# A change to a kernel

A Trainium2 kernel in raw Bass. Each change is traced through the code before it is run; then its result is given, and at the end why.

## The inputs

From the reference program:

~~~python
kernel_name = 'mk_seq_preln_d2_jaxref_r4_53f6dd'
~~~

The reference program's inputs, by name, type and shape:

~~~text
L0_attn_x: float32 [4, 1024, 256]
L0_attn_ln_w: float32 [256]
L0_attn_ln_b: float32 [256]
L0_attn_Wi: float32 [64, 256]
L0_attn_bi: float32 [64]
L0_attn_Wf: float32 [64, 256]
L0_attn_bf: float32 [64]
L0_attn_Wz: float32 [64, 256]
L0_attn_bz: float32 [64]
L0_attn_Wo: float32 [64, 256]
L0_attn_bo: float32 [64]
L0_attn_Wp: float32 [256, 64]
L0_attn_bp: float32 [256]
L0_ffn_w12: float32 [8, 1024, 256]
L0_ffn_w3: float32 [8, 256, 512]
L0_ffn_gate_w: float32 [8, 256]
L1_attn_Q: float32 [64, 256, 16]
L1_attn_K: float32 [64, 256, 16]
L1_attn_V: float32 [64, 256, 16]
L1_attn_W: float32 [256, 64, 16]
L1_ffn_gate_w: bfloat16 [32, 256]
L1_ffn_bias: float32 [32]
L1_ffn_W1: bfloat16 [32, 256, 128]
L1_ffn_W3: bfloat16 [32, 256, 128]
L1_ffn_W2: bfloat16 [32, 128, 256]
L1_ffn_sw1: bfloat16 [128, 256]
L1_ffn_sw3: bfloat16 [128, 256]
L1_ffn_sw2: bfloat16 [256, 128]
~~~

## The kernel

This version passes the check below. Parts that the changes do not touch are left out, as marked.

~~~python
from contextlib import ExitStack
import concourse.bass as bass
from concourse import mybir
F32 = mybir.dt.float32
F32R = mybir.dt.float32r
BF16 = mybir.dt.bfloat16
I32 = mybir.dt.int32
U32 = mybir.dt.uint32
ALU = mybir.AluOpType
ACT = mybir.ActivationFunctionType
AX_X = mybir.AxisListType.X
P = 128
# ... lines 13 to 25 left out
    def done(self, ins):
        ins.then_inc(self.sem, 1)
        self.n += 1
# ... lines 29 to 31 left out
def network(nc, x_in, a_params, w12T, w3T, gate0T, wqkT, wvT, woT, swT, bias1, ewT, out):
    B, S, D = x_in.shape
    T = B * S
    NT = T // P
    KD = D // P
    E0 = gate0T.shape[2]
# ... lines 38 to 44 left out
    G = 4
    GT = G * P
    NG = T // GT
# ... lines 48 to 53 left out
    QT = S // P
# ... lines 55 to 69 left out
    with ExitStack() as ctx:
# ... lines 71 to 81 left out
        tokens = sb("tokens", [P, NT, 1], U32)
# ... lines 83 to 87 left out
        means = sb("means", [P, NT])
        variances = sb("variances", [P, NT])
        rstds = sb("rstds", [P, NT])
        rstds_tmp = sb("rstds_tmp", [P, NT])
        shifts = sb("shifts", [P, NT])
# ... lines 93 to 106 left out
        X = place("X", [P, NT, D])
# ... lines 108 to 112 left out
        PS = ctx.enter_context(nc.psum_tensor("PS", [P, 8, 512], F32))
# ... lines 114 to 144 left out
        a_stat = place("a_stat", [P, 2 * QT, 6])
        a_mv = place("a_mv", [P, 2 * QT, 2])
# ... lines 147 to 151 left out
        SCAT0 = 16 * NT * K0 // RBUF
# ... lines 153 to 286 left out
        d_acc = place("d_acc", [P, NT, D])
# ... lines 288 to 291 left out
        d_acc1 = place("d_acc1", [P, NT, D])
# ... lines 293 to 298 left out
        s_dve = sem("dve_steps")
# ... lines 300 to 316 left out
        s_x1 = sem("x1_ready")
# ... lines 318 to 323 left out
        s_bxn = sem("b_xn_ready")
        s_btp = sem("b_xn_transposed")
        s_bxT = sem("b_xT_ready")
        s_bsc = sem("b_scores_ready")
# ... lines 328 to 330 left out
        s_bpre = sem("b_prefix_ready")
# ... lines 332 to 350 left out
        s_xs = sem("x1_stored")
# ... lines 352 to 421 left out
        def tile_of(t, n):
            return X[:, bass.ds(t + n, 1), :].rearrange("p a d -> p (a d)")
# ... lines 424 to 437 left out
        def collect_moments(dve, st, t, n, stat, mv):
            st.sync()
            dve.memset(rtmp[:, :], 0.0)
            for q in range(n):
                st.done(dve.bn_aggr(mv[:, q, :], stat[:, q, :]))
            st.sync()
            st.done(dve.tensor_copy(means[:, bass.ds(t, n)], mv[:, 0:n, 0]))
            st.done(dve.tensor_copy(variances[:, bass.ds(t, n)], mv[:, 0:n, 1]))
            st.sync()
        def all_rstds(dve, st, t=0, n=NT):
            v = variances[:, bass.ds(t, n)]
            st.done(dve.tensor_scalar(v, v, 1.0, EPS, ALU.mult, ALU.add))
            st.sync()
            rsqrt(dve, st, v, rstds[:, bass.ds(t, n)], rstds_tmp[:, bass.ds(t, n)])
        def apply_norm(dve, t, rows, xn_ready):
            for q in range(G):
                dve.tensor_scalar(rows[:, q, :], tile_of(t, q), means[:, bass.ds(t + q, 1)], rstds[:, bass.ds(t + q, 1)],
# ... lines 455 to 524 left out
        GP = 2 * S // GT
# ... lines 526 to 529 left out
        def _(sp):
# ... lines 531 to 533 left out
            for c in range(GP, NG):
                sp.dma_start(X[:, c * G:(c + 1) * G, :], x_tiles[:, c * G:(c + 1) * G, :]).then_inc(s_x[c], 16)
            sp.dma_start(b_gwT[:, :, :], gate0T).then_inc(s_gwv, 16)
            def store_x1(g):
                sp.wait_ge(s_x1, (g + 1) * G)
                sp.dma_start(acc0[g * GT:(g + 1) * GT, :].rearrange("(q p) d -> p q d", p=P), X[:, g * G:(g + 1) * G, :]).then_inc(s_xs, 16)
# ... lines 540 to 546 left out
            for g in range(GP):
# ... lines 548 to 551 left out
            with sp.Fori(0, NT + C1 // P) as r:
                sp.dma_start(acc[1][bass.ds(r * P, P), :], zeros[:, :]).then_inc(s_dax, 16)
            for r in range(NT, NT + C1 // P):
                sp.dma_start(acc[0][r * P:(r + 1) * P, :], zeros[:, :]).then_inc(s_dax, 16)
            sp.dma_start(acc0[T:T + P, :], zeros[:, :]).then_inc(s_xs, 16)
            for g in range(GP, NG):
# ... lines 558 to 681 left out
            for n in range(2):
                sp.wait_ge(s_scat[n], SCAT0 + 16 * NT * K1 // 2)
# ... lines 684 to 697 left out
        def _(pool):
# ... lines 699 to 707 left out
            st.done(pool.iota(tokens[:, :, 0], pattern=[[P, NT]], base=0, channel_multiplier=1))
# ... lines 709 to 725 left out
            for n in range(NT):
                pool.wait_ge(s_axn, n + 1)
                t = n // (2 * QT) * (2 * QT) + SCAN_GROUPS[n // (2 * QT)][n // G % GP] * G + n % G
                pool.tensor_tensor(tile_of(0, t), tile_of(0, t), a_bp, ALU.add).then_inc(s_abp, 1)
            def low_weights(k, e):
                pool.wait_ge(s_wh, (1 - k) * E0 + (e + 1))
                cols = slice(e * 2 * H0, (e + 1) * 2 * H0)
                pool.tensor_tensor(b_w12l[:, k, cols], b_w12T[:, k, cols], b_w12h[k][:, cols].bitcast(F32), ALU.subtract).then_inc(s_wpl, 1)
# ... lines 734 to 744 left out
            for e in range(LO_DVE, E0):
                low_weights(0, e)
            pool.wait_ge(s_xs, 16 * (NG + 1))
# ... lines 748 to 834 left out
            def add_rows(e, half, q):
                j = q % 2
                if not (isinstance(half, int) and half == 0):
                    pool.wait_ge(s_dyst[j], half * 32)
# ... lines 839 to 843 left out
            pool.wait_ge(s_dax, 16 * (NT + 2 * (C1 // P) + ZERO_PARTS))
# ... lines 845 to 850 left out
        def _(act):
# ... lines 852 to 858 left out
            def make_rows(p, i):
# ... lines 860 to 864 left out
                if p * GP + i >= 2:
                    act.wait_ge(s_atp, p * GP + (i - 1))
                for q in range(G):
                    n = g * G + q
                    m = i * G + q
                    act.activation(a_rows[i % 2][:, q, :], tile_of(p * (2 * QT), n), ACT.Identity, bias=a_shift[p][:, m:m + 1],
                                   scale=a_rstd[p][:, m:m + 1]).then_inc(s_axn, 1)
            def take_gate_xT(p, i):
                g = SCAN_GROUPS[p][i]
                act.wait_ge(s_atp, p * GP + (i + 1))
# ... lines 875 to 878 left out
                                   bias=a_lnb[:, k:k + 1], scale=a_lnw[:, k:k + 1]).then_inc(s_axT, 1)
            def take_gates(p, *places):
                for i in places:
                    n = GATES[p][i]
                    g, c = n // 2, n % 2
                    act.wait_ge(s_agate, p * 8 + (i + 1))
                    dst = (a_lf[p], a_li[p], a_z, a_o)[g]
                    fn = (ACT.Identity, ACT.Identity, ACT.Tanh, ACT.Tanh)[g]
                    act.activation(dst[:, c * 512:(c + 1) * 512], PS[:, i % (4, 2)[p], :], fn,
                                   bias=a_hbo[:, 0:1] if g == 3 else a_bias[:, g:g + 1], scale=0.5 if g == 3 else 1.0).then_inc(s_agev, 1)
            def scan_exps(p, n):
                act.wait_ge(s_ascan, p * 3 + (n + 1))
                m = (a_fs, a_is, a_c[p])[n]
                act.activation(m[:, :], m[:, :], (ACT.Exp, ACT.Exp, ACT.Tanh)[n]).then_inc(s_aexp, 1)
            def take_xT(g):
                act.wait_ge(s_btp, g + 1)
                act.activation(b_xT[g % 2][:, :, :].rearrange("p k t -> p (k t)"),
                               PS[:, 6:8, :].rearrange("p a n -> p (a n)"), ACT.Copy).then_inc(s_bxT, 1)
            def router_exp(g):
                act.wait_ge(s_bgap, g + 1)
                act.activation(b_ex[:, :], b_gap[:, :], ACT.Exp).then_inc(s_bex, 1)
            def high_weights(k, half):
                act.wait_ge(s_bw, 16 * E0 * KD)
                for e in range(half * E0 // 2, (half + 1) * E0 // 2):
                    cols = slice(e * 2 * H0, (e + 1) * 2 * H0)
                    act.activation(b_w12h[k][:, cols], b_w12T[:, k, cols], ACT.Copy).then_inc(s_wh, 1)
            make_rows(0, 0)
            make_rows(0, 1)
            take_gate_xT(0, 0)
            take_gate_xT(0, 1)
            make_rows(0, 2)
            make_rows(0, 3)
            take_gate_xT(0, 2)
            take_gates(0, 0)
            take_gate_xT(0, 3)
            take_gates(0, *range(1, 6))
            scan_exps(0, 0)
            take_gates(0, 6)
            scan_exps(0, 1)
            take_gates(0, 7)
            make_rows(1, 0)
            make_rows(1, 1)
            scan_exps(0, 2)
            take_gate_xT(1, 0)
            make_rows(1, 2)
            take_gate_xT(1, 1)
            make_rows(1, 3)
            take_gate_xT(1, 2)
            take_gate_xT(1, 3)
            take_gates(1, 0, 1, 2, 3)
            take_xT(0)
            scan_exps(1, 0)
            scan_exps(1, 1)
            act.wait_ge(s_ah, 1)
            take_gates(1, 4, 5)
            router_exp(0)
# ... lines 935 to 951 stand in the diff
                act.wait_ge(s_btt, n + 3)
                act.activation(b_tT[0][:, j, :, :].rearrange("p k t -> p (k t)"), PS[:, 4, 0:D], ACT.Copy).then_inc(s_btT, 1)
            def tanh_half(n, j):
                act.wait_ge(s_bh1, n + 1)
                act.activation(b_sg[:, j, :], PS[:, 2 * j, :], ACT.Tanh, scale=0.5).then_inc(s_bsg, 1)
            def take_hidden(n, j):
                act.wait_ge(s_bht, n + 1)
                act.activation(b_hT[0][:, :, :].rearrange("p k t -> p (k t)"), PS[:, 5, :], ACT.Copy).then_inc(s_bhT, 1)
            def high_second(n):
                e = act.value_load(b_tei[0:1, bass.ds(n, 1)], min_val=0, max_val=E0 - 1)
                if not (isinstance(n, int) and n == 0):
                    act.wait_ge(s_by, n)
                act.activation(b_w3[0][:, :, :], b_w3T[:, :, bass.ds(e * D, D)], ACT.Copy).then_inc(s_w3h, 1)
            def take_y(n, r):
                act.wait_ge(s_by, n + 1)
                act.wait_ge(s_btk, n + 3)
                if not (isinstance(n, int) and n < BY):
                    act.wait_ge(s_bst, n * 16 - 16 * (BY - 1))
                act.sem_inc(s_pass, 1)
                act.activation(b_y[:, r, :], PS[:, 6 + r % 2, 0:D], ACT.Identity, bias=zeros[:, 0:1],
                               scale=b_wt[:, r:r + 1]).then_inc(s_bye, 1)
            def tile_step(n, r):
                tanh_half(n, r % 2)
                take_hidden(n - 1, 1 - r % 2)
                if not (isinstance(n, int) and n == TILES0 - 1):
                    take_rows(n + 1, 1 - r % 2)
                high_second(n)
                take_y(n - 1, (r - 1) % BY)
            act.wait_ge(s_bplan, 2)
            act.wait_ge(s_bw3, 16 * KH)
            take_rows(0, 0)
            tanh_half(0, 0)
            take_rows(1, 1)
            high_second(0)
            for n in range(1, BY + 1):
                tile_step(n, n % BY)
                if n <= ZERO_PARTS:
                    part = T // ZERO_PARTS
                    act.dma_start(acc[0][(n - 1) * part:n * part, :].rearrange("(q p) d -> p q d", p=P),
                                  zeros[:, :].rearrange("p (a d) -> p a d", a=1).broadcast_to([P, part // P, D])).then_inc(s_dax, 16)
            with act.Fori(0, TILES0 // BY - 2) as i:
                for r in range(1, BY + 1):
                    tile_step(i * BY + (BY + r), r % BY)
            for n in range((TILES0 // BY - 1) * BY + 1, TILES0):
                tile_step(n, n % BY)
            take_hidden(TILES0 - 1, (TILES0 - 1) % 2)
            take_y(TILES0 - 1, (TILES0 - 1) % BY)
            finish_stage(act, 1)
            for m in c_q2 + c_k2:
                st.done(act.activation(m[DQ:P, :], zeros[DQ:P, 0:1].broadcast_to([P - DQ, S]), ACT.Copy))
            st.sync()
            act.wait_ge(s_cset, 1)
            act.sem_inc(s_cset, 1)
            def high_qk(H, nth, h):
                act.wait_ge(s_cw[h], nth * 16 + 16)
                act.activation(c_st[h][0][:, :, :], c_stf[h][:, :, :], ACT.Copy).then_inc(s_wh, 1)
# ... lines 1008 to 1011 left out
            def make_xn(batch, g):
# ... lines 1013 to 1016 left out
                for q in range(G):
                    t = batch * QT + (g * G + q)
                    act.activation(xn[g][:, q, :], tile_of(t, 0), ACT.Identity, bias=shifts[:, bass.ds(t, 1)],
                                   scale=rstds[:, bass.ds(t, 1)]).then_inc(s_cxn, 1)
            def rows_of(b, g, n):
                act.wait_ge(s_stat, b + 6)
                if not (isinstance(g, int) and g < 2):
                    act.wait_ge(s_scat[n], g * (8 * G * K1) + (SCAT0 - 8 * n * G * K1))
                act.sem_inc(s_pass, 1)
                for q in range(G):
                    t = g * G + q
                    act.activation(r_rows[n][:, q, 0:D], tile_of(t, 0), ACT.Identity, bias=shifts[:, bass.ds(t, 1)],
                                   scale=rstds[:, bass.ds(t, 1)]).then_inc(s_dxn, 1)
            def last_rows(n):
# ... lines 1031 to 1033 left out
                for q in range(G):
                    t = (NG - 2 + n) * G + q
                    act.activation(r_rows[n][:, q, 0:D], tile_of(t, 0), ACT.Identity, bias=shifts[:, t:t + 1],
                                   scale=rstds[:, t:t + 1]).then_inc(s_dxn, 1)
            def take_xT(batch, g, table):
                for k in range(KD):
                    act.wait_ge(s_ctp, batch * (KD * S // GT) + (g * KD + k + 1))
                    act.activation(c_xT[0][:, k, g * GT:(g + 1) * GT], PS[:, TURN_BANK[table[f"X{g * KD + k}"][0]], :], ACT.Copy).then_inc(s_cxh, 1)
# ... lines 1042 to 1088 left out
            def head_exps(b, hp, h, nxt, route, tables):
# ... lines 1090 to 1103 left out
                if fetch:
                    take_xT(b + 1, 0, table)
# ... lines 1106 to 1113 left out
                if fetch:
                    take_xT(b + 1, 1, table)
# ... lines 1116 to 1119 left out
                for n, a in enumerate(ROUTE_AT * route):
                    if hd == a:
                        rows_of(b, b * 2 + (n - 2), n)
# ... lines 1123 to 1160 left out
            take_xT(0, 0, first_turns())
# ... lines 1162 to 1167 left out
            take_xT(0, 1, first_turns())
# ... lines 1169 to 1218 left out
            def take_y(e, half, q, reused=True):
                act.wait_ge(s_dey, e + (EBUF + 1))
                act.wait_ge(s_dgt, e * 2 + (2 * EBUF + 2))
                if reused:
                    act.wait_ge(s_dyst[q % 2], half * 32 - 32)
# ... lines 1224 to 1254 left out
                act.dma_start(out_rows[g * GT:(g + 1) * GT, :].rearrange("(q p) d -> p q d", p=P), X[:, g * G:(g + 1) * G, :]).then_inc(s_out, 16)
        @block.vector
        def _(dve):
            st = Steps(dve, s_dve)
            st.done(dve.memset(a_m[:, 0:1], 0.0))
            def x_statistics(p, first, last):
                part = slice(first * G, last * G)
                for i in range(first, last):
                    g = SCAN_GROUPS[p][i]
                    dve.wait_ge(s_x[p * GP + g], 16)
                    for q in range(G):
                        st.done(dve.bn_stats(a_xstat[:, i * G + q, :], tile_of(p * (2 * QT), g * G + q)))
                st.sync()
                dve.memset(rtmp[:, :], 0.0)
                for n in range(first * G, last * G):
                    st.done(dve.bn_aggr(a_xmv[:, n, :], a_xstat[:, n, :]))
                st.sync()
                st.done(dve.tensor_scalar(a_var[:, part], a_xmv[:, part, 1], 1.0 + EPS, EPS * EPS, ALU.mult, ALU.add))
                st.sync()
                rsqrt(dve, st, a_var[:, part], a_rstd[p][:, part], a_tmp[:, part])
                st.done(dve.scalar_tensor_tensor(a_shift[p][:, part], a_xmv[:, part, 0], -1.0, a_rstd[p][:, part], ALU.mult, ALU.mult))
                st.sync()
                dve.sem_inc(s_stat, 1)
            def scan_states(p):
                lf, li = a_lf[p], a_li[p]
                dve.wait_ge(s_agev, p * 8 + (3, 2)[p])
                st.done(dve.tensor_scalar(lf[:, :], lf[:, :], -20.0, 20.0, ALU.max, ALU.min))
                dve.wait_ge(s_agev, p * 8 + 4)
                st.done(dve.tensor_scalar(li[:, :], li[:, :], -20.0, 20.0, ALU.max, ALU.min))
                st.sync()
                st.done(dve.tensor_tensor_scan(a_m[:, 1:], lf[:, :], li[:, :], 0.0, ALU.add, ALU.max))
                st.sync()
                st.done(dve.tensor_tensor(a_fs[:, :], a_m[:, 0:S], lf[:, :], ALU.add))
                st.sync()
                st.done(dve.tensor_tensor(a_fs[:, :], a_fs[:, :], a_m[:, 1:], ALU.subtract))
                st.sync()
                dve.sem_inc(s_ascan, 1)
                st.done(dve.tensor_tensor(a_is[:, :], li[:, :], a_m[:, 1:], ALU.subtract))
                st.sync()
                dve.sem_inc(s_ascan, 1)
            def scan_cells(p):
                dve.wait_ge(s_agev, p * 8 + 6)
                dve.wait_ge(s_aexp, p * 3 + 2)
                st.done(dve.tensor_tensor(a_is[:, :], a_is[:, :], a_z[:, :], ALU.mult))
                st.sync()
                st.done(dve.tensor_tensor_scan(a_c[p][:, :], a_fs[:, :], a_is[:, :], 0.0, ALU.mult, ALU.add))
                st.sync()
                dve.sem_inc(s_ascan, 1)
            def make_h(p):
                dve.wait_ge(s_agev, p * 8 + 8)
                dve.wait_ge(s_aexp, p * 3 + 3)
                st.done(dve.scalar_tensor_tensor(a_h[p][:, :], a_o[:, :], 1.0, a_c[p][:, :], ALU.add, ALU.mult))
                st.sync()
                dve.sem_inc(s_ah, 1)
            def add_projections(p, tiles):
                for n in tiles:
                    dve.wait_ge(s_abp, p * (2 * QT) + (n + 1) if p else 2 * QT)
# ... lines 1312 to 1318 stand in the diff
                dve.wait_ge(s_x1, p * (2 * QT) + 2 * QT)
# ... lines 1320 to 1325 stand in the diff
                dve.tensor_tensor(b_w12l[:, k, cols], b_w12T[:, k, cols], b_w12h[k][:, cols].bitcast(F32), ALU.subtract).then_inc(s_wdl, 1)
            def rows_of(g):
                if g >= RBUF:
                    dve.wait_ge(s_bxnf, g - RBUF + 1)
                apply_norm(dve, g * G, b_rows[g % RBUF][:, :, 0:D], s_bxn)
            idx = b_idx[:, :, 0].rearrange("p (g k) -> p g k", g=G)
            def choose_pair(g):
                n = g % RBUF
                dve.wait_ge(s_bsc, g + 1)
                st.done(dve.tensor_copy(b_s8[:, :, :].rearrange("p g e -> p (g e)"), PS[:, 2 + g % 2, 0:G * E0]))
                st.sync()
                dve.memset(rtmp[:, :], 0.0)
                for q in range(G):
                    st.done(dve.max(b_top[:, q, :], b_s8[:, q, :]))
                st.sync()
                dve.memset(rtmp[:, :], 0.0)
                for q in range(G):
                    st.done(dve.max_index(b_ix[:, q, :], b_top[:, q, :], b_s8[:, q, :]))
                st.done(dve.tensor_tensor(b_gap[:, :], b_top[:, :, 1], b_top[:, :, 0], ALU.subtract))
                st.sync()
                dve.sem_inc(s_bgap, 1)
                st.done(dve.tensor_copy(idx, b_ix[:, :, 0:K0]))
                st.sync()
                st.done(dve.tensor_tensor(b_oh[:, :, :, :].rearrange("p g k e -> p (g k) e"),
                                          iota[:, 0:E0].rearrange("p (a e) -> p a e", a=1).broadcast_to([P, G * K0, E0]),
                                          b_idx[:, :, :].broadcast_to([P, G * K0, E0]), ALU.is_equal))
                st.done(dve.tensor_copy(b_rows[n][:, :, FIRST:FIRST + 1], idx[:, :, 0:1]))
                st.done(dve.tensor_copy(b_rows[n][:, :, TOK:TOK + 1].bitcast(U32), tokens[:, g * G:(g + 1) * G, :]))
                st.sync()
                st.done(dve.tensor_tensor(b_ohs[:, :, :], b_oh[:, :, 0, :], b_oh[:, :, 1, :], ALU.add))
                st.sync()
                dve.sem_inc(s_boh, 1)
            def place_pair(g):
                n = g % RBUF
                st.done(dve.tensor_reduce(b_gsum[:, :], b_ohs[:, :, :].rearrange("p g e -> p e g"), AX_X, ALU.add))
                dve.wait_ge(s_bex, g + 1)
                st.done(dve.tensor_scalar(b_den[:, :], b_ex[:, :], 1.0, None, ALU.add))
                st.sync()
                st.done(dve.reciprocal(b_den[:, :], b_den[:, :]))
                st.sync()
                st.done(dve.tensor_tensor(b_rows[n][:, :, SECOND], b_den[:, :], b_ex[:, :], ALU.mult))
                st.sync()
                st.done(dve.tensor_tensor(b_rows[n][:, :, GAP], b_den[:, :], b_rows[n][:, :, SECOND], ALU.subtract))
                dve.wait_ge(s_bpre, g + 1)
                pre = PS[:, 2 + g % 2, 256:256 + G * E0].rearrange("p (g e) -> p g e", g=G)
                for k in range(K0):
                    st.done(dve.tensor_tensor(b_tmp[:, :, k, :], b_oh[:, :, k, :], pre, ALU.mult))
                st.sync()
                dve.sem_inc(s_bpr, 1)
                st.done(dve.tensor_tensor(b_sum[:, :], b_sum[:, :], b_gsum[:, :], ALU.add))
                st.done(dve.tensor_reduce(b_pos[:, :, :].rearrange("p g k -> p (g k)"),
                                          b_tmp[:, :, :, :].rearrange("p g k e -> p (g k) e"), AX_X, ALU.add))
                st.sync()
                st.done(dve.scalar_tensor_tensor(b_slot[n][:, :, :], idx, float(REGION), b_pos[:, :, :], ALU.mult, ALU.add))
                st.sync()
                dve.sem_inc(s_bslot, 1)
            st.done(dve.memset(b_sum[:, :], 0.0))
            x_statistics(0, 0, 2)
            x_statistics(0, 2, 4)
            x_statistics(1, 0, 4)
            scan_states(0)
            scan_cells(0)
            make_h(0)
            add_projections(0, range(2 * QT))
            pair_moments(0)
            rows_of(0)
            rows_of(1)
            scan_states(1)
            choose_pair(0)
            place_pair(0)
            scan_cells(1)
            rows_of(2)
            make_h(1)
            rows_of(3)
            choose_pair(1)
            place_pair(1)
# ... lines 1402 to 1419 stand in the diff
            st.sync()
            st.done(dve.tensor_scalar(b_nti[:, :], b_cnt[:, :], float(P - 1), None, ALU.add))
            st.done(dve.scalar_tensor_tensor(b_zrow[:, :], iota[:, 0:E0], float(REGION), b_cnt[:, :], ALU.mult, ALU.add))
            st.sync()
            st.done(dve.tensor_copy(b_zrowi[:, :], b_zrow[:, :]))
            st.sync()
            dve.sem_inc(s_bplan, 1)
            st.done(dve.tensor_scalar(b_nti[:, :], b_nti[:, :], P.bit_length() - 1, None, ALU.logical_shift_right))
            st.sync()
            st.done(dve.tensor_copy(b_nt[:, :], b_nti[:, :]))
            st.sync()
            st.done(dve.tensor_tensor_scan(b_end[:, :], ones[:, 0:E0], b_nt[:, :], 0.0, ALU.mult, ALU.add))
            st.sync()
            tiles = iota[:, 0:TILES0]
            st.done(dve.memset(b_te[:, :], 0.0))
            st.done(dve.memset(b_ts[:, :], 0.0))
            for e in range(E0 - 1):
                st.sync()
                st.done(dve.tensor_scalar(b_tt[:, :], tiles, b_end[:, e:e + 1], b_end[:, e:e + 1], ALU.is_ge, ALU.mult))
                st.done(dve.scalar_tensor_tensor(b_te[:, :], tiles, b_end[:, e:e + 1], b_te[:, :], ALU.is_ge, ALU.add))
                st.sync()
                st.done(dve.tensor_tensor(b_ts[:, :], b_ts[:, :], b_tt[:, :], ALU.max))
            st.sync()
            st.done(dve.tensor_copy(b_tei[:, :], b_te[:, :]))
            st.done(dve.tensor_tensor(b_tt[:, :], tiles, b_ts[:, :], ALU.subtract))
            st.sync()
            st.done(dve.tensor_scalar(b_tt[:, :], b_tt[:, :], float(P), None, ALU.mult))
            st.sync()
            st.done(dve.scalar_tensor_tensor(b_tt[:, :], b_te[:, :], float(REGION), b_tt[:, :], ALU.mult, ALU.add))
            st.sync()
            st.done(dve.tensor_scalar(b_ts[:, :], tiles, b_end[:, E0 - 1:E0], None, ALU.is_lt))
            st.done(dve.tensor_scalar(b_tt[:, :], b_tt[:, :], b_zrow[:, E0 - 1:E0], None, ALU.subtract))
            st.sync()
            st.done(dve.tensor_tensor(b_tt[:, :], b_tt[:, :], b_ts[:, :], ALU.mult))
            st.sync()
            st.done(dve.tensor_scalar(b_rowi[:, :], b_tt[:, :], b_zrow[:, E0 - 1:E0], None, ALU.add))
            st.sync()
            dve.sem_inc(s_bplan, 1)
            def low_rows(n, j):
                dve.wait_ge(s_btT, n + 1)
                dve.tensor_tensor(b_tT[1][:, j, :, :].rearrange("p k t -> p (k t)"), PS[:, 4, 0:D],
                                  b_tT[0][:, j, :, :].rearrange("p k t -> p (k t)").bitcast(F32), ALU.subtract).then_inc(s_btl, 1)
            def low_second(n):
                e = dve.value_load(b_tei[0:1, bass.ds(n, 1)], min_val=0, max_val=E0 - 1)
                dve.wait_ge(s_w3h, n + 1)
                dve.tensor_tensor(b_w3[1][:, :, :], b_w3T[:, :, bass.ds(e * D, D)], b_w3[0][:, :, :].bitcast(F32),
                                  ALU.subtract).then_inc(s_w3l, 1)
            def low_hidden(n):
                dve.wait_ge(s_bhT, n + 1)
                dve.tensor_tensor(b_hT[1][:, :, :].rearrange("p k t -> p (k t)"), PS[:, 5, :],
                                  b_hT[0][:, :, :].rearrange("p k t -> p (k t)").bitcast(F32), ALU.subtract).then_inc(s_bhl, 1)
            def tile_step(n, r):
                j = r % 2
                if not (isinstance(n, int) and n == 0):
                    low_second(n - 1)
                dve.wait_ge(s_bsg, n + 1)
                st.done(dve.scalar_tensor_tensor(b_hid[:, j, :], b_sg[:, j, :], 1.0, PS[:, 2 * j, :], ALU.add, ALU.mult))
# ... lines 1477 to 1492 left out
            for e in range(LO_DVE):
                low_weights(0, e)
# ... lines 1495 to 1507 left out
            def moments(g):
                for q in range(G):
                    st.done(dve.bn_stats(stat[:, q, :], tile_of(g * G, q)))
                collect_moments(dve, st, g * G, G, stat, mv)
            def ready_rstds(t, n):
                all_rstds(dve, st, t, n)
# ... lines 1514 to 1517 left out
            late_var, late_rstd, late_tmp = variances[:, QT:NT], rstds[:, QT:NT], rstds_tmp[:, QT:NT]
            def late_root(n):
# ... lines 1520 to 1532 left out
                else:
                    st.done(dve.scalar_tensor_tensor(shifts[:, QT:NT], means[:, QT:NT], -1.0, late_rstd, ALU.mult, ALU.mult))
# ... lines 1535 to 1850 left out
            def low_rows(e, q, half, reused):
                j = q % 2
                if reused:
                    dve.wait_ge(s_dyst[j], half * 32 - 16 * EBUF + 32)
# ... lines 1855 to 1875 left out
            for j in range(2):
                low_rows(j, j, 0, False)
            gate_hidden(0, 0, 0, True)
            for e in range(1, E1):
                gate_hidden(e, e % EBUF, e // EBUF, e + 2 < E1)
                low_hidden(e - 1, (e - 1) % 2)
                if e - 1 in LATE:
                    shared_gate(LATE[e - 1])
                if e - 4 in LATE:
                    shared_add(LATE[e - 4])
            low_hidden(E1 - 1, 1)
            for sums, loaded, count, ready in ((d_acc, s_x, 48, None), (d_acc1, s_sum, 16 * (E1 // EBUF) + 16, s_x4)):
                for g in range(NG):
                    dve.wait_ge(loaded[g], count)
                    x = X[:, g * G:(g + 1) * G, :].rearrange("p q d -> p (q d)")
                    if ready is None:
                        st.done(dve.tensor_tensor(x, x, sums[:, g * G:(g + 1) * G, :].rearrange("p q d -> p (q d)"), ALU.add))
                    else:
                        if g == 0:
                            st.sync()
                            dve.sem_inc(s_pass, 1)
                        dve.tensor_tensor(x, x, sums[:, g * G:(g + 1) * G, :].rearrange("p q d -> p (q d)"), ALU.add).then_inc(s_x4, 1)
        @block.tensor
        def _(pe):
            pe.wait_ge(s_const, 1)
            pe.wait_ge(s_we, 1)
            def gate_transposes(p, i):
                pe.wait_ge(s_axn, p * (GP * G) + G * (i + 1))
                if p * GP + i >= 2:
                    pe.wait_ge(s_axT, (p * GP + (i - 1 + p)) * KD)
                transpose_group(pe, 6 - 2 * (i % 2) * (1 - p), a_rows[i % 2]).then_inc(s_atp, 1)
            def gates(p, *places):
                for i in places:
                    n = GATES[p][i]
                    g, c, banks = n // 2, n % 2, (4, 2)[p]
                    pe.wait_ge(s_axT, (p * GP + (GP if p or c else 2)) * KD)
                    if i >= banks:
                        pe.wait_ge(s_agev, p * 8 + (i - banks + 1))
                    elif p:
                        pe.wait_ge(s_agev, 8)
                    for b in range(2):
                        for k in range(KD):
                            ins = pe.matmul(PS[b * N:(b + 1) * N, i % banks, :], a_wT[:, k, g, :],
                                            a_xT[:, k, b * S + c * 512:b * S + (c + 1) * 512],
                                            start=(k == 0), stop=(k == KD - 1))
                    ins.then_inc(s_agate, 1)
            def projections(p, tiles):
                pe.wait_ge(s_ah, p + 1)
                for n in tiles:
                    b, t = n // QT, n % QT
                    if n >= 2 or p:
                        pe.wait_ge(s_x1, p * (2 * QT) + (n - 1))
                    else:
                        pe.wait_ge(s_axT, GP * KD)
                    pe.matmul(PS[:, 4 + n % 2, 0:D], a_h[p][:, t * P:(t + 1) * P], a_wpT[b], start=True, stop=True).then_inc(s_ay, 1)
            def router_transposes(g):
                pe.wait_ge(s_bxn, g * G + G)
# ... lines 1933 to 1949 stand in the diff
                    dst = PS[:, 2 + g % 2, 256 + q * E0:256 + (q + 1) * E0]
                    pe.matmul(dst, onesb[:, :], b_sum[:, :], start=True, stop=False)
                    for r in range(q):
                        pe.matmul(dst, onesb[:, :], b_ohs[:, r, :], start=False, stop=False)
                    ins = pe.matmul(dst, tri[:, :], b_ohs[:, q, :], start=False, stop=True)
                ins.then_inc(s_bpre, 1)
            gate_transposes(0, 0)
            gate_transposes(0, 1)
            gates(0, 0)
            gate_transposes(0, 2)
            gates(0, 1)
            gate_transposes(0, 3)
            gates(0, *range(2, 8))
            gate_transposes(1, 0)
            for g in range(GP):
                projections(0, range(g * 4, g * 4 + 4))
                if g + 1 < GP:
                    gate_transposes(1, g + 1)
            gates(1, 0, 1, 2, 3)
            pe.wait_ge(s_gwv, 16)
            router_transposes(0)
            router_scores(0)
            gates(1, 4, 5)
            count_before(0)
# ... lines 1974 to 1987 stand in the diff
            pe.sem_inc(s_btt, 2)
            pe.sem_inc(s_bhid, 2)
            pe.sem_inc(s_bye, 2)
            pe.sem_inc(s_btk, 2)
            def expert_of(n):
                return pe.value_load(b_tei[0:1, bass.ds(n, 1)], min_val=0, max_val=E0 - 1)
            def transpose_rows(n, half, j):
                pe.wait_ge(s_bin[j], half * 16 + 16)
                if not (isinstance(n, int) and n == 0):
                    pe.wait_ge(s_btl, n)
                for k in range(KD):
                    ins = pe.transpose(PS[:, 4, k * P:(k + 1) * P], b_xt[:, j, k * P:(k + 1) * P], ident[:, :])
                ins.then_inc(s_btt, 1)
            def hidden(n, j, c, e):
                if c == 0:
                    pe.wait_ge(s_btl, n + 1)
                    pe.wait_ge(s_bhid, n + 1)
                    pe.sem_inc(s_pass, 1)
                cols = bass.ds(e * (2 * H0) + c * H0, H0)
                for k in range(KD):
                    pe.matmul(PS[:, 2 * j + c, :], b_tT[0][:, j, k, :], b_w12h[k][:, cols], start=(k == 0), stop=False)
                    pe.matmul(PS[:, 2 * j + c, :], b_tT[0][:, j, k, :], b_w12l[:, k, cols], start=False, stop=False)
                    ins = pe.matmul(PS[:, 2 * j + c, :], b_tT[1][:, j, k, :], b_w12h[k][:, cols], start=False, stop=(k == KD - 1))
                ins.then_inc((s_bh1, s_bh2)[c], 1)
            def transpose_hidden(n, j):
                pe.wait_ge(s_bhid, n + 3)
                for k in range(KH):
                    ins = pe.transpose(PS[:, 5, k * P:(k + 1) * P], b_hid[:, j, k * P:(k + 1) * P], ident[:, :])
                ins.then_inc(s_bht, 1)
            def second_layer(n, j):
                pe.wait_ge(s_bhT, n + 1)
                pe.wait_ge(s_w3l, n + 1)
                pe.wait_ge(s_bye, n + 1)
                pe.sem_inc(s_pass, 1)
                for k in range(KH):
                    for w in range(2):
                        pe.matmul(PS[:, 6 + j, 0:D], b_hT[0][:, k, :], b_w3[w][:, k, :], start=(k == 0 and w == 0), stop=False)
                pe.wait_ge(s_bhl, n + 1)
                for k in range(KH):
                    ins = pe.matmul(PS[:, 6 + j, 0:D], b_hT[1][:, k, :], b_w3[0][:, k, :], start=False, stop=(k == KH - 1))
                ins.then_inc(s_by, 1)
            transpose_rows(0, 0, 0)
            pe.wait_ge(s_wdl, E0 + LO_DVE)
            pe.wait_ge(s_wpl, E0 - LO_DVE)
            e = expert_of(0)
            for c in range(2):
                hidden(0, 0, c, e)
            def tile_products(n, half, j):
                e = expert_of(n)
                transpose_rows(n, half, j)
                if not (isinstance(n, int) and n == 1):
                    second_layer(n - 2, j)
                hidden(n, j, 0, e)
                transpose_hidden(n - 1, 1 - j)
                hidden(n, j, 1, e)
            tile_products(1, 0, 1)
# ... lines 2044 to 2049 left out
            last = TILES0 - 1
            second_layer(last - 1, (last - 1) % 2)
            transpose_hidden(last, last % 2)
            second_layer(last, last % 2)
# ... lines 2054 to 2077 left out
            def values(batch, a, table, tiles=range(QT)):
                for t in tiles:
# ... lines 2080 to 2184 left out
            def head_products(b, hp, h, nxt, route, tables):
# ... lines 2186 to 2197 left out
                def projections(*steps):
                    for n in steps * more:
                        project(H + 2, pair + 1, h, n)
# ... lines 2201 to 2221 left out
                else:
                    projections(0)
                    maxima(7)
                    projections(1)
                    if h == 1:
                        z_units(2, 3)
                    projections(2)
# ... lines 2229 to 2239 left out
                if fetch:
                    transpose_x(b + 1, 1, table)
                    projections(0, 1, 2)
# ... lines 2243 to 2252 left out
                projections(3, 4)
                maxima_ahead(0)
                projections(5)
# ... lines 2256 to 2498 left out
~~~

## The check

Each version is built for the chip and then run in the instruction-level simulator with its race detector on. The run must end, and the outputs must be finite and agree with the reference within bounds. A version can fail by a data race, a semaphore race, a deadlock, NaN or inf, wrong values, a read of memory that it has not written, or a refusal by the build. The simulator fills memory that was never written with NaN and refuses most reads of bytes that still belong to an earlier tile.

## Change 1, to the kernel above

~~~diff
--- before.py
+++ after.py
@@ -935,17 +935,20 @@
             take_gates(1, 6, 7)
             scan_exps(1, 2)
             take_xT(1)
-            for g in range(1, NG):
+            for g in range(1, 3):
+                take_xT(g + 1)
+                router_exp(g)
+            for g in range(3, NG):
+                router_exp(g)
+                if g == 5:
+                    high_weights(1, 0)
+                    high_weights(1, 1)
                 if g + 1 < NG:
                     take_xT(g + 1)
-                router_exp(g)
-                if g in (GP - 1, GP):
-                    high_weights(1, g + 1 - GP)
-                if g == NG - 2:
-                    act.wait_ge(s_bxn, NT)
-                    act.wait_ge(s_xs, 16 * (NG + 1))
-                if g >= NG - 2:
-                    high_weights(0, g + 2 - NG)
+            act.wait_ge(s_bxn, NT)
+            act.wait_ge(s_xs, 16 * (NG + 1))
+            for half in range(2):
+                high_weights(0, half)
             act.wait_ge(s_bplan, 1)
             empty_tails(act, range(E0 // 2, E0))
             def take_rows(n, j):
@@ -1312,7 +1315,7 @@
                     dve.wait_ge(s_ay, p * (2 * QT) + (n + 1))
                     dve.tensor_tensor(tile_of(p * (2 * QT), n), PS[:, 4 + n % 2, 0:D], tile_of(p * (2 * QT), n),
                                       ALU.add).then_inc(s_x1, 1)
-                    if n:
+                    if n > tiles[0]:
                         dve.wait_ge(s_x1, p * (2 * QT) + n)
                         st.done(dve.bn_stats(a_stat[:, n - 1, :], tile_of(p * (2 * QT), n - 1)))
             def pair_moments(p):
@@ -1320,6 +1323,12 @@
                 st.done(dve.bn_stats(a_stat[:, 2 * QT - 1, :], tile_of(p * (2 * QT), 2 * QT - 1)))
                 collect_moments(dve, st, p * (2 * QT), 2 * QT, a_stat, a_mv)
                 all_rstds(dve, st, p * (2 * QT), 2 * QT)
+            def half_moments(p, half):
+                last = half * QT + QT - 1
+                dve.wait_ge(s_x1, p * (2 * QT) + last + 1)
+                st.done(dve.bn_stats(a_stat[:, last, :], tile_of(p * (2 * QT), last)))
+                collect_moments(dve, st, p * (2 * QT) + half * QT, QT, a_stat[:, half * QT:half * QT + QT, :], a_mv)
+                all_rstds(dve, st, p * (2 * QT) + half * QT, QT)
             def low_weights(k, e):
                 dve.wait_ge(s_wh, (1 - k) * E0 + (e + 1))
                 cols = slice(e * 2 * H0, (e + 1) * 2 * H0)
@@ -1402,18 +1411,27 @@
             add_projections(1, range(QT))
             choose_pair(2)
             place_pair(2)
+            half_moments(1, 0)
+            rows_of(4)
+            choose_pair(3)
+            place_pair(3)
+            rows_of(5)
+            choose_pair(4)
+            place_pair(4)
             add_projections(1, range(QT, 2 * QT))
-            pair_moments(1)
-            rows_of(4)
-            for g in range(GP - 1, NG):
+            choose_pair(5)
+            place_pair(5)
+            half_moments(1, 1)
+            rows_of(6)
+            low_weights(1, 0)
+            rows_of(7)
+            for e in range(1, 4):
+                low_weights(1, e)
+            for g in (6, 7):
                 choose_pair(g)
-                if g >= GP:
-                    low_weights(1, 2 * (g - GP) + 1)
                 place_pair(g)
-                if g < NG - 1:
-                    low_weights(1, 2 * (g + 1 - GP))
-                if g + 2 < NG:
-                    rows_of(g + 2)
+            for e in range(4, E0):
+                low_weights(1, e)
             dve.sem_inc(s_boh, 1)
             dve.wait_ge(s_bpre, NG + 1)
             st.done(dve.tensor_copy(b_cnt[:, :], PS[:, 0, 0:E0]))
@@ -1933,17 +1951,18 @@
                 if g:
                     pe.wait_ge(s_bxT, g)
                 transpose_group(pe, 6, b_rows[g % RBUF]).then_inc(s_btp, 1)
-            def router_scores(g):
+            def router_scores(g, tiles=range(G)):
                 pe.wait_ge(s_bxT, g + 1)
                 if g >= 2:
                     pe.wait_ge(s_bpr, g - 1)
                 else:
                     pe.wait_ge(s_agev, 8)
-                for q in range(G):
+                for q in tiles:
                     for k in range(KD):
                         ins = pe.matmul(PS[:, 2 + g % 2, q * E0:(q + 1) * E0], b_xT[g % 2][:, k, q * P:(q + 1) * P], b_gwT[:, k, :],
                                         start=(k == 0), stop=(k == KD - 1))
-                ins.then_inc(s_bsc, 1)
+                if tiles[-1] == G - 1:
+                    ins.then_inc(s_bsc, 1)
             def count_before(g):
                 pe.wait_ge(s_boh, g + 1)
                 for q in range(G):
@@ -1974,14 +1993,28 @@
             gates(1, 6, 7)
             router_transposes(1)
             router_scores(1)
-            for g in range(1, NG):
-                if g + 1 < NG:
-                    router_transposes(g + 1)
+            for g in range(1, 3):
+                router_transposes(g + 1)
                 count_before(g)
-                if g + 1 < NG:
-                    router_scores(g + 1)
-                if g <= 2:
-                    projections(1, range((g - 1) * QT, g * QT))
+                router_scores(g + 1)
+                if g == 1:
+                    projections(1, range(QT))
+            for g in (4, 5):
+                router_transposes(g)
+                count_before(g - 1)
+                if g == 4:
+                    router_scores(g)
+            for n in range(QT):
+                projections(1, [QT + n])
+                if 1 <= n <= G:
+                    router_scores(5, [n - 1])
+            count_before(5)
+            for g in (6, 7):
+                router_transposes(g)
+                if g == 7:
+                    count_before(6)
+                router_scores(g)
+            count_before(7)
             pe.wait_ge(s_boh, NG + 1)
             pe.matmul(PS[:, 0, 0:E0], onesb[:, :], b_sum[:, :], start=True, stop=True).then_inc(s_bpre, 1)
             pe.wait_ge(s_bplan, 2)
~~~

### Trace

Step 1. Hunks in order.
- ACT router loop: order of `take_xT`, `router_exp`, `high_weights` changes (PSUM banks 6-7, `b_xT`, `b_ex`, `b_w12h`; `s_bxT`, `s_bex`, `s_wh`).
- `add_projections`: `if n:` becomes `if n > tiles[0]:` (`a_stat` rows).
- New `half_moments` (`a_stat`, `a_mv`, `means`, `variances`, `rstds`).
- DVE main order: `rows_of(4)`, `rows_of(5)` and pairs 3 to 5 move ahead of, or just behind, projections 8-15; `low_weights(1, e)` is regrouped.
- `router_scores` takes `tiles`; `s_bsc` is incremented only with the last tile.
- PE main order: projections 8-15 interleave with the scores of group 5 (banks 3, 4, 5).

Step 2. Sizes. The old loop calls `low_weights(1, ...)` with 2*(g-GP)+1 and 2*(g+1-GP). The new literal groups 6, 7 fit NG = 8, so NT = 32; with GP = 4, S = 1024 and QT = 8. The old calls cover 0..7, and PE waits `s_wdl` for `E0 + LO_DVE`, so E0 = 8. The new calls 0, then 1..3, then 4..7 also total 8. RBUF is left out; `rows_of(3)` precedes `place_pair(1)`, which would block with RBUF = 2, so 4 is consistent with the slots.

Step 3. Is every `a_stat` row written? For p = 0, tiles[0] = 0, so nothing changes. For p = 1, first half, n = 1..7 writes rows 0..6 and `half_moments(1, 0)` writes row 7 after `s_x1` >= 24. In the second half n = 9..15 writes rows 8..14 and `half_moments(1, 1)` writes row 15 after 32. Row 7 would have been skipped by neither form; it is written once. Covered.

Step 4. Are the moments placed and ordered correctly? Half 0 aggregates rows 0..7 into `mv` 0..7 and copies to `means[16:24]`; `rows_of(4)` and `rows_of(5)` read tiles 16..23. Half 1 aggregates rows 8..15 into the same `mv` 0..7 and copies to 24..31. `collect_moments` opens with `st.sync()` and closes with one, so reuse of `a_mv` follows its earlier reads. The end of `rsqrt` is not printed, but `x_statistics` reads `a_rstd` directly after it, just as `rows_of` reads `rstds`. The Trainium skill warns on the VectorE page that a same-engine read after write needs a semaphore; these syncs supply it.

Step 5. Could the engines block each other, groups 1 to 3? PE: transposes(2) (`s_bxn` 12, `s_bxT` 2), count(1) (`s_boh` 2), scores(2) (`s_bxT` 3, `s_bpr` 1), projections 0..7. ACT: `take_xT(2)`, then `router_exp(1)`. `place_pair(1)` gets `s_bex` 2 and `s_bpre` 2. DVE then adds tiles 0..7; PE transposes(3) needs `s_bxn` 16, met by the earlier `rows_of(3)`. ACT `take_xT(3)`, `router_exp(2)`; `choose_pair(2)` has `s_bsc` 3. `place_pair(2)` gets `s_bex` 3 and `s_bpre` 3. All advance.

Step 6. Groups 4 and 5. PE scores(3) needs `s_bpr` 2. Transposes(4) needs `s_bxn` 20, from `rows_of(4)` after half 0, which needs only `s_x1` 24. Count(3) needs `s_boh` 4 from `choose_pair(3)`, with `s_bsc` 4 already posted. ACT at g = 3 runs `router_exp(3)` (`s_bgap` 4), then `take_xT(4)`, so `place_pair(3)` finishes. Scores(4) needs `s_bxT` 5 and `s_bpr` 3. Transposes(5) needs `s_bxn` 24, posted by `rows_of(5)` after `place_pair(3)`. Count(4) needs `s_boh` 5; `choose_pair(4)` has `s_bsc` 5. ACT `router_exp(4)`, `take_xT(5)`. `place_pair(4)` completes and DVE reaches the second projections.

Step 7. The interleaved stretch. Projection 8 waits `s_x1` 23, so tile 6, the previous user of bank 4, has been read. Projection 9 waits 24; scores(5, [0]) waits `s_bxT` 6 and `s_bpr` 4, both posted. Projection 12 waits 27, then scores(5, [3]) increments `s_bsc` to 6. Projection 15 waits 30. DVE adds tiles and needs nothing from the scores. Then `choose_pair(5)` sees 6, count(5) sees `s_boh` 6. No cycle.

Step 8. Does splitting the scores break accumulation or collide in bank 3? Each q chain over KD runs unbroken from start to stop in its columns. The PSUM page says a first matmul clears bits over the bank but not data, so finished columns stay. DVE's reads of bank 3 by pair 3 ended before `s_bpr` 4, and meanwhile DVE reads banks 4 and 5 (and bank 2 for pair 4). The later count(5) starts after `choose_pair(5)` posts `s_boh`, hence after that read of bank 3. No overlap.

Step 9. Groups 6 and 7. ACT at g = 5: `router_exp(5)` (`s_bgap` 6), both halves of `high_weights(1)`, then `take_xT(6)`. PE transposes(6) needs `s_bxn` 28; `rows_of(6)` follows half 1. `low_weights(1, 0)` needs `s_wh` 1, whose ACT producer waits on no later DVE line. Scores(6) needs `s_bxT` 7 and `s_bpr` 5. `rows_of(7)` gives `s_bxn` 32 for transposes(7); count(6) needs `s_boh` 7, from `choose_pair(6)` with `s_bsc` 7. ACT `router_exp(6)`, `take_xT(7)`; scores(7) needs 8 and `s_bpr` 6. Count(7) closes with `s_bpre` 8; the tail posts `s_boh` 9 and `s_bpre` 9.

Step 10. Buffer reuse. `b_xT[g % 2]` is overwritten by `take_xT(g)` after transposes(g), which PE issues after scores(g-2) for every g; the TensorE page gives matmuls in-order completion. Banks 6-7 are guarded by `s_bxT` >= g. `b_rows` slots wait `s_bxnf`: `rows_of(5)` needs 2, `rows_of(7)` needs 4, with slots 1 and 3 posted by `place_pair` earlier on DVE. `b_ex`, `b_gap`, `b_ohs` and `b_sum` stay serial, because each `choose_pair(g+1)` follows `place_pair(g)`.

Step 11. `s_wh` order: k = 1 gives 1..8, k = 0 gives 9..16, matching `(1 - k) * E0 + (e + 1)`. The waits on `s_bxn` NT and `s_xs` still precede `high_weights(0, ...)`.

Step 12. Could `b_w12h[1]` share bytes with something still live? Before, its first write followed `choose_pair(3)`, behind `pair_moments(1)`. Now it follows `choose_pair(5)`, which is behind all reads of the projections but ahead of `half_moments(1, 1)` reading `a_stat` and writing `a_mv`. The addresses given by `place` are left out, as are the gates of the weight loads on SP and of the Pool scatter. The printed lines show no overlap; this remains an open risk. The `a_h`, `a_wpT` and gate reads all precede it through `s_x1` 32.

Step 13. Weighing. No wait cycle, miscount, missing row or bank conflict was found. The riskiest new access is the score matmuls into bank 3 amid the projections, closed by `pe.wait_ge(s_bpr, g - 1)`. Next is `high_weights(1, 0)` before the second half's moments, whose placement is unseen. If there is a fault, a data race on such overlaid memory would be likeliest. The forecast is that it passes.

Verdict before the run: it passes the check (chance of passing: 75 in 100).

### Result

The version passed the check. It also gave the right result on a Trainium2 chip.

## Why change 1 passed

A near version failed with a data race:

~~~text
PsumBankConflict: PSUM bank conflict (core 0): DVE READ(PS) and the earlier PE WRITE(PS) both use PSUM bank 2, partitions 0-31, and nothing orders them: the earlier instruction is PE instruction #324 and engine DVE is only synchronized with PE instructions through #310.
Prior Instruction I-18706 :  PE Matmult out=[dt.float32@PS_set+1304:[[4096, 128], [1, 8]]] in=[dt.bfloat16@b_ohs_106_set+24:[[32, 128], [1, 8]], dt.bfloat16@tri_set:[[128, 128], [1, 128]]] start_tensor_calc=False stop_tensor_calc=True tile_size=(128, 128) tile_position=(0, 0)  update:S[b_prefix_ready]++1
[cut]
~~~

From that version to this one:

~~~diff
--- before.py
+++ after.py
@@ -2005,5 +2005,4 @@
                 if g == 4:
                     router_scores(g)
-            count_before(4)
             for n in range(QT):
                 projections(1, [QT + n])
~~~

It holds because each group is counted once. In `for g in (4, 5):` the second trip runs `count_before(g - 1)`, which is the count of group 4 in bank 2. DVE's `dve.wait_ge(s_bpre, g + 1)` in `place_pair(4)` then asks for 5, and no later PE write to bank 2 can start before `router_scores(6)` passes `pe.wait_ge(s_bpr, g - 1)`, which asks for 5 and follows DVE's read.

The near version has a further `count_before(4)` after that loop. Its `pe.wait_ge(s_boh, g + 1)` is already met, so it rewrites bank 2 with no guard against the reader.

The message fits by count. One count has 2 + 3 + 4 + 5 = 14 matmuls, and 324 - 310 = 14: DVE is ordered behind the first count's last matmul, while #324 is the second's. Offset 1304 = 2 * 512 + 256 + 24 is the q = 3 block of bank 2, and the instruction increments `b_prefix_ready`. The message does not name the DVE instruction; it is likely the `pre` read in `place_pair(4)`. The rule comes from the message, and the PSUM page of the Trainium skill agrees: two engines on one bank and quadrant must be ordered. The near version on a chip: not run.

The trace in hindsight. The forecast was right. Steps 6 and 9 decide it: one count of group 4, then "Scores(6) needs `s_bxT` 7 and `s_bpr` 5", which keeps bank 2 safe.

Step 10 is false in "with slots 1 and 3 posted by `place_pair`": apart from the step semaphore of `st.done`, the printed `place_pair` increments only `s_bpr` and `s_bslot`; the increments of `s_bxnf` are left out.

Step 12 is false in "precede it through `s_x1` 32": before `choose_pair(5)` DVE waits `s_ay` 32 and at most `s_x1` 31; 32 is first awaited in `half_moments(1, 1)`.

Step 2's RBUF = 4 is an inference from left-out lines, used again in step 10. The pass settles, for the simulator, step 12's doubt about overlaid memory under `b_w12h[1]`; the separate chip run gave the right result.

To carry over. When a PE loop is unrolled or reordered, list which groups each producer call covers and check that each appears once: a repeated call passes its already met wait and rewrites a PSUM bank that its consumer has been released to read.
